# Rescheduling of the next batch's transition steps, the layer-1 chunk half rounding and splitting, and the layer-norm statistics in a hand-synchronised two-layer GNN kernel

A Trainium2 kernel in raw Bass, reviewed for correctness before it was run.

## The reference

~~~python
import numpy as np
import jax
import jax.numpy as jnp
def _softmax(x, axis=-1):
    return jax.nn.softmax(x, axis=axis)
def _gelu(x):
    return jax.nn.gelu(x, approximate=True)
def _silu(x):
    return jax.nn.silu(x)
def _sigmoid(x):
    return jax.nn.sigmoid(x)
def _layernorm(x, axis=-1, eps=1e-05):
    m = jnp.mean(x, axis=axis, keepdims=True)
    v = jnp.var(x, axis=axis, keepdims=True)
    return (x - m) / jnp.sqrt(v + eps)
def _scatter_add(tgt, idx, src, axis=0):
    return tgt.at[idx].add(src)
def _segment_sum(src, seg, n):
    return jax.ops.segment_sum(src, seg, n)
kernel_name = 'mk_adj_preln_d2_adj_r2_ffab6e'
def setup_inputs(seed: int=0):
    np.random.seed(seed)
    _w = jnp.asarray
    def _rec_inputs():
        import jax
        import jax.numpy as jnp
        _gk = jax.random.key(seed)
        x = -0.0002928 + 1 * jax.random.normal(jax.random.fold_in(_gk, 1), (8, 1024, 256), jnp.float32)
        _a = jax.random.bernoulli(jax.random.fold_in(_gk, 2), 0.00390625, (8, 1024, 1024))
        _a = jnp.logical_or(_a, jnp.swapaxes(_a, -1, -2))
        _a = jnp.logical_or(_a, jnp.eye(1024, dtype=bool))
        _af = _a.astype(jnp.float32)
        _af = _af * jax.random.uniform(jax.random.fold_in(_gk, 3), (8, 1024, 1024), jnp.float32, 0.05, 1)
        adj = _af
        return (x, adj)
    x, adj = _rec_inputs()
    def _L0_gnn_setup():
        import jax, jax.numpy as jnp
        import numpy as np
        B, N, DIN, DOUT, K = (4, 1024, 256, 256, 3)
        key = jax.random.key(seed)
        ks = jax.random.split(key, 8)
        X = jax.random.normal(ks[0], (B, N, DIN), dtype=jnp.float32)
        A = jax.random.uniform(ks[1], (B, N, N), dtype=jnp.float32)
        Wv = jax.random.normal(ks[2], (DIN, DOUT), dtype=jnp.float32) * 0.02
        bv = jax.random.normal(ks[3], (DOUT,), dtype=jnp.float32) * 0.02
        aw = jax.random.normal(ks[4], (2 * DOUT, 1), dtype=jnp.float32) * 0.05
        ab = jax.random.normal(ks[5], (1,), dtype=jnp.float32) * 0.05
        Wk = jax.random.normal(ks[6], (K, DIN, DOUT), dtype=jnp.float32) * 0.02
        bk = jax.random.normal(ks[7], (K, DOUT), dtype=jnp.float32) * 0.02
        return {'X': X, 'A': A, 'Wv': Wv, 'bv': bv, 'aw': aw, 'ab': ab, 'Wk': Wk, 'bk': bk}
    _L0_gnn_all = _L0_gnn_setup()
    _L0_gnn_in = {k: v for k, v in _L0_gnn_all.items() if k in ('Wv', 'bv', 'aw', 'ab', 'Wk', 'bk')}
    del _L0_gnn_all
    def _L1_gnn_setup():
        import jax, jax.numpy as jnp
        import numpy as np
        N = 4096
        F = 256
        C = 256
        key = jax.random.key(seed)
        k1, k2, k3 = jax.random.split(key, 3)
        X = jax.random.normal(k1, (1, N, F), dtype=jnp.float32)
        A = jax.random.uniform(k2, (1, N, N), dtype=jnp.float32)
        kernel = jax.random.normal(k3, (F, C), dtype=jnp.float32) * (1.0 / np.sqrt(F))
        bias = jnp.zeros((C,), dtype=jnp.float32)
        return {'X': X, 'A': A, 'kernel': kernel, 'bias': bias}
    _L1_gnn_all = _L1_gnn_setup()
    _L1_gnn_in = {k: v for k, v in _L1_gnn_all.items() if k in ('kernel', 'bias')}
    del _L1_gnn_all
    return {'x': x, 'adj': adj, 'L0_gnn_Wv': _L0_gnn_in['Wv'], 'L0_gnn_bv': _L0_gnn_in['bv'], 'L0_gnn_aw': _L0_gnn_in['aw'], 'L0_gnn_ab': _L0_gnn_in['ab'], 'L0_gnn_Wk': _L0_gnn_in['Wk'], 'L0_gnn_bk': _L0_gnn_in['bk'], 'L1_gnn_kernel': _L1_gnn_in['kernel'], 'L1_gnn_bias': _L1_gnn_in['bias']}
def reference(x, adj, L0_gnn_Wv, L0_gnn_bv, L0_gnn_aw, L0_gnn_ab, L0_gnn_Wk, L0_gnn_bk, L1_gnn_kernel, L1_gnn_bias):
    import jax
    import jax.numpy as jnp
    def _L0_gnn_ref(X, A, Wv, bv, aw, ab, Wk, bk):
        import jax, jax.numpy as jnp
        import numpy as np
        B, N, DIN, DOUT, K = (4, 1024, 256, 256, 3)
        d = Wv.shape[1]
        Xw = X @ Wv + bv
        sj = Xw @ aw[:d, 0]
        si = Xw @ aw[d:, 0]
        e = jax.nn.leaky_relu(sj[:, None, :] + si[:, :, None] + ab[0], negative_slope=0.2)
        alpha_matrix = A * jnp.exp(e)
        transition = alpha_matrix / (jnp.sum(alpha_matrix, axis=-1, keepdims=True) + 1e-12)
        H = jnp.zeros(X.shape[:-1] + (d,), dtype=X.dtype)
        Xk = X
        for k in range(Wk.shape[0]):
            H = H + Xk @ Wk[k] + bk[k]
            Xk = jnp.einsum('bij,bjd->bid', transition, Xk)
        return jax.nn.relu(H)
    def _L1_gnn_ref(X, A, kernel, bias):
        import jax, jax.numpy as jnp
        import numpy as np
        N = 4096
        F = 256
        C = 256
        Ah = A + jnp.eye(A.shape[-1], dtype=A.dtype)[None, :, :]
        dh = jax.lax.rsqrt(jnp.sum(Ah, axis=-1))
        An = dh[:, :, None] * Ah * dh[:, None, :]
        out = jnp.einsum('bnm,bmf,fc->bnc', An, X, kernel) + bias
        return jax.nn.relu(out)
    h = jnp.maximum(_layernorm(x, axis=-1), 0.0)
    x = x + _L0_gnn_ref(h, adj, L0_gnn_Wv, L0_gnn_bv, L0_gnn_aw, L0_gnn_ab, L0_gnn_Wk, L0_gnn_bk)
    h = jnp.maximum(_layernorm(x, axis=-1), 0.0)
    x = x + _L1_gnn_ref(h, adj, L1_gnn_kernel, L1_gnn_bias)
    return x
_drawn_inputs = setup_inputs
def setup_inputs(seed=0):
    import zlib
    import numpy as np
    out = dict(_drawn_inputs(seed))
    spreads = {'L1_gnn_bias': (0.0, 0.1)}
    factors = {'L0_gnn_Wv': 8.0, 'L0_gnn_bv': 27.023, 'L0_gnn_aw': 8.0}
    for name, (base, spread) in spreads.items():
        noise = np.random.default_rng([zlib.crc32(name.encode()), seed]).standard_normal(out[name].shape)
        drawn = base * np.exp(spread * noise) if base else spread * noise
        out[name] = jnp.asarray(drawn.astype(out[name].dtype))
    for name, factor in factors.items():
        out[name] = (out[name] * factor).astype(out[name].dtype)
    return out
~~~

## The kernel before

This version passed the check below.

Parts that the change does not touch are left out, as marked.

~~~python
import numpy as np
import concourse.bass as bass
from concourse import mybir
from contextlib import ExitStack
F32 = mybir.dt.float32
F32R = mybir.dt.float32r
ALU = mybir.AluOpType
ACT = mybir.ActivationFunctionType
def gnn_two_layers(nc, x, adj, adj_t, wv_t, bv, aw, ab, wk, bk, w_l1, bias_l1, out):
    B, N, D = x.shape
    P = 128
    NT = N // P
    KD = D // P
    NG = NT // 2
    NU = NT
    HJ = NT // 2
    HALVES = [(k, h) for k in range(NU + 1) for h in range(2)]
    T_D = {2: HALVES[0:1], 3: HALVES[1:2]}
    T_V = {-1: HALVES[2:3], 0: HALVES[3:4], 1: HALVES[4:5], 3: HALVES[5:6], 4: HALVES[6:7]}
    T_Z = {i: HALVES[7 + i:8 + i] for i in range(8)}
    T_U = {i: HALVES[15 + i:16 + i] for i in range(3)}
    T_U_DVE = T_U
    BEFORE_U = 15
    ROWS_U = {0: (0,), 1: (1,), 2: (2,), 3: (3, 4), 4: (5, 6), 5: (7,)}
    STATS_V = {0: (0,), 2: (1,)}
    STATS_U = {0: (2, 3), 1: (4,), 2: (5, 6), 3: (7,)}
    LOW_ON_POOL = (0, 1, 6)
    TS, RS = 2, 4
    PHASES = 3 * NT
    EPS_LN, EPS_ROW, SLOPE = 1e-5, 1e-12, 0.2
    ctx = ExitStack()
    with ctx:
        def sb(name, shape, dt=F32):
            return ctx.enter_context(nc.sbuf_tensor(name, shape, dt))
        def pb(name, shape):
            return ctx.enter_context(nc.psum_tensor(name, shape, F32))
        def sem(name):
            return ctx.enter_context(nc.semaphore(name))
        t_hi = sb("t_hi", [P, NT, NT, P], F32R)
        t_lo = sb("t_lo", [P, NT, NT, P], F32R)
        tg_a = sb("tg_a", [P, TS, 2, HJ, P])
        tg_e = sb("tg_e", [P, TS, 2, HJ, P])
        a_raw = sb("a_raw", [P, RS, N])
        a_hi = sb("a_hi", [P, 2, NT, P], F32R)
        a_lo = sb("a_lo", [P, 2, NT, P], F32R)
        wa_hi = sb("wa_hi", [P, KD, 2 * D], F32R)
        wa_lo = sb("wa_lo", [P, KD, 2 * D], F32R)
        wb_hi = sb("wb_hi", [P, KD, D + 2], F32R)
        wb_lo = sb("wb_lo", [P, KD, D + 2], F32R)
        wl_hi = sb("wl_hi", [P, KD, D], F32R)
        wl_lo = sb("wl_lo", [P, KD, D], F32R)
        vi_hi = sb("vi_hi", [P, KD, P], F32R)
        vi_lo = sb("vi_lo", [P, KD, P], F32R)
        h0 = sb("h0", [P, NT, D])
# ... lines 55 to 108 left out
        x_res_loaded = [sem(f"x_res_loaded{s}") for s in range(2)]
        tg_loaded = [sem(f"tg_loaded{s}") for s in range(TS)]
        raw_loaded = [sem(f"raw_loaded{s}") for s in range(RS)]
        stored = [sem(f"stored{s}") for s in range(2)]
        tp0_full, tp1_full = sem("tp0_full"), sem("tp1_full")
        si_full = sem("si_full")
        da_full, db_full, l1_full = sem("da_full"), sem("db_full"), sem("l1_full")
        acc_full = sem("acc_full")
        ht0_hi_done, ht1_hi_done = sem("ht0_hi_done"), sem("ht1_hi_done")
        ht0_ready, ht1_ready = sem("ht0_ready"), sem("ht1_ready")
        si_ready = sem("si_ready")
        g2_hi_done, g2_ready = sem("g2_hi_done"), sem("g2_ready")
        p0_ready = sem("p0_ready")
        score_done, leaky_done, e_ready = sem("score_done"), sem("leaky_done"), sem("e_ready")
        prod_ready = sem("prod_ready")
        t_hi_done, t_ready = sem("t_hi_done"), sem("t_ready")
# ... lines 125 to 129 left out
        weights_rounded = sem("weights_rounded")
        z_half_full = sem("z_half_full")
        stats_seen = sem("stats_seen")
        h0_ready, h1_ready = sem("h0_ready"), sem("h1_ready")
        v_tmp_done, x1_ready = sem("v_tmp_done"), sem("x1_ready")
        y_hi_done, y_ready = sem("y_hi_done"), sem("y_ready")
        diag_done = sem("diag_done")
        a_hi_done = [sem(f"a_hi_done{h}") for h in range(2)]
        a_ready = [sem(f"a_ready{h}") for h in range(2)]
        z_tmp_done, o_ready = sem("z_tmp_done"), sem("o_ready")
        x_v = x.rearrange("b (t p) d -> b p t d", p=P)
# ... lines 141 to 144 left out
        def t_view(t, u):
            cp, jh = u // 2, u % 2
            return t[:, 2 * cp:2 * cp + 2, jh * HJ:(jh + 1) * HJ, :]
        def a_half(part, i, h):
            return part[:, i % 2, h * HJ:(h + 1) * HJ].rearrange("p q i -> p (q i)")
        def load_t_unit(eng, b, u):
            eng.dma_start(tg_a[:, u % TS].rearrange("p s q i -> p (s q i)"),
                          adj_t[b, u // 2, u % 2].rearrange("p s c -> p (s c)")).then_inc(tg_loaded[u % TS], 16)
        def next_unit(b, u, last):
            if u + TS < NU:
                return b, u + TS
            return None if last else (b + 1, u + TS - NU)
        block = ctx.enter_context(nc.Block())
        @block.sync
        def _(sp):
# ... lines 160 to 169 left out
            def rows(b):
                for t in range(NT):
                    if t < RS:
                        sp.wait_ge(a_ready[1], b * NT + NT - RS + t + 1)
                    else:
                        sp.wait_ge(rows_done, b * NT + t - RS + 1)
                    sp.dma_start(a_raw[:, t % RS, :], adj_v[b, :, t]).then_inc(raw_loaded[t % RS], 16)
            def stores(b, i):
                sp.wait_ge(o_ready, b * NT + i + 1)
                sp.dma_start(out_v[b, :, i], o_tile[:, i % 2, :]).then_inc(stored[i % 2], 16)
            def load_chunk(b, i):
                if i < RS:
                    sp.wait_ge(rows_done, b * NT + NT - RS + i + 1)
                else:
                    sp.wait_ge(a_ready[1], b * NT + i - RS + 1 + NT)
                sp.dma_start(a_raw[:, i % RS, :].rearrange("p (h c) -> p h c", h=2),
                             chunk(adj_t, b, i)).then_inc(raw_loaded[i % RS], 16)
            def load_h0(b):
                sp.wait_ge(tp0_full, b * NG)
                sp.dma_start(h0[:, :, :], x_v[b]).then_inc(h0_loaded, 16)
            def batch(b, left):
                rows(b)
                for i in range(RS):
                    load_chunk(b, i)
                if left > 1:
                    load_h0(b + 2)
                for i in range(NT):
                    sp.wait_ge(x1_ready, b * NT + i + 1)
                    sp.dma_start(x_res[:, i % 2, :], x_v[b, :, i]).then_inc(x_res_loaded[i % 2], 16)
                for i in range(RS, NT):
                    load_chunk(b, i)
                    stores(b, i - RS)
                for i in range(NT - RS, NT):
                    stores(b, i)
            load_h0(1)
            with nc.sync.Fori(0, B - 3, 2) as b:
                batch(b, 2)
                batch(b + 1, 2)
            batch(B - 2, 1)
            batch(B - 1, 0)
            for s in range(2):
                sp.wait_ge(stored[s], 16 * (B * NT // 2 + 1))
        @block.gpsimd
        def _(pool):
            pool.sem_inc(a_ready[0], NT)
            pool.sem_inc(a_ready[1], NT)
            nc.gpsimd.memset(mhalf[:, :], -0.5)
            nc.gpsimd.memset(ident[:, :], 0.0).then_inc(ident_zero, 1)
            pool.wait_ge(ident_zero, 1)
            nc.gpsimd.affine_select(out=ident[:, :], in_=ident[:, :], compare_op=ALU.not_equal, fill=1.0,
                                    base=0, pattern=[[-1, P]], channel_multiplier=1).then_inc(ident_ready, 1)
            def power(dst, src, ready, count, done, c=slice(0, NT)):
                pool.wait_ge(ready, count)
                nc.gpsimd.tensor_tensor(dst[:, c], src[:, c], mhalf[:, c], ALU.pow).then_inc(done, 1)
            def g1_split(b, i):
                pool.wait_ge(g1_hi_done, b * NT + i + 1)
                nc.gpsimd.tensor_tensor(g1_lo[:, i, :], g1_tmp[:, i % 2, :], g1_hi[:, i, :].bitcast(F32),
                                        ALU.subtract).then_inc(g1_ready, 1)
            def a_split(b, i, halves=(0, 1)):
                for h in halves:
                    pool.wait_ge(a_hi_done[h], b * NT + i + 1)
                    nc.gpsimd.tensor_tensor(a_half(a_lo, i, h), a_raw[:, i % RS, h * N // 2:(h + 1) * N // 2],
                                            a_half(a_hi, i, h).bitcast(F32), ALU.subtract).then_inc(a_ready[h], 1)
            def t_low(b, u):
                pool.wait_ge(t_hi_done, b * NU + u + 1)
                nc.gpsimd.tensor_tensor(t_view(t_lo, u), tg_e[:, u % TS], t_view(t_hi, u).bitcast(F32),
                                        ALU.subtract).then_inc(t_ready, 1)
            def batch(b, last):
                for i in range(NT):
                    g1_split(b, i)
                    for k, half in T_U.get(i, ()):
                        if half == 1 and k - 1 in LOW_ON_POOL:
                            t_low(b, k - 1)
                    if i == 3 and not last:
                        power(rstd0, ve0, ve0_ready, b + 2, rstd0_ready)
                power(dh, row_a1, rows1_done, b + 1, dh_ready)
                a_split(b, 0)
                a_split(b, 1)
                for i in range(-1, NT):
                    if i % 2 and i > 0:
                        g = i // 2
                        power(rstd1, ve1, ve1_ready, b * NG + g + 1, rstd1_ready, slice(2 * g, 2 * g + 2))
                    for k, half in T_V.get(i, ()):
                        if half == 1 and k - 1 in LOW_ON_POOL and not last:
                            t_low(b + 1, k - 1)
                a_split(b, 2, (0,))
                a_split(b, 3, (0,))
                for i in range(NT):
                    if i + 2 < NT:
                        a_split(b, i + 2, (1,))
                    if 0 < i < NT - 3:
                        a_split(b, i + 3, (0,))
                    for k, half in T_Z.get(i, ()):
                        if half == 1 and k - 1 in LOW_ON_POOL and not last:
                            t_low(b + 1, k - 1)
            power(rstd0, ve0, ve0_ready, 1, rstd0_ready)
            for k, half in HALVES[:BEFORE_U]:
                if half == 1 and k - 1 in LOW_ON_POOL:
                    t_low(0, k - 1)
            with nc.gpsimd.Fori(0, B - 3, 2) as b:
                batch(b, False)
                batch(b + 1, False)
            batch(B - 2, False)
            batch(B - 1, True)
        @block.scalar
        def _(act):
            def transposed_hi(g, full, b, done):
                act.wait_ge(full, b * NG + g + 1)
                nc.scalar.activation(ht_hi[:, g % 2], tp[:, g % 2], ACT.Relu).then_inc(done, 1)
            def dense0(b, t):
                act.wait_ge(da_full, b * NT + t + 1)
                nc.scalar.copy(p1[:, t, :], da[:, t % 2, 0:D])
                nc.scalar.copy(g2_hi[:, t, 0:D], da[:, t % 2, D:2 * D]).then_inc(g2_hi_done, 1)
            def si_copy(b, g):
                act.wait_ge(si_full, b * NG + g + 1)
                nc.scalar.copy(si[:, g * 2 * P:(g + 1) * 2 * P], ps[:, 0:2 * P]).then_inc(si_ready, 1)
            def exponential(b, k):
                act.wait_ge(leaky_done, b * NU + k + 1)
                nc.scalar.activation(tg_e[:, k % TS], tg_e[:, k % TS], ACT.Exp).then_inc(e_ready, 1)
            def t_step(b, k, half, last, first=False, between=None):
                s = k % TS
                if half == 0 and k < NU:
                    if not (first and k < TS):
                        act.wait_ge(t_ready, b * NU + k - TS + 1)
                    c = slice(k // 2 * 2 * P, (k // 2 + 1) * 2 * P)
                    for q in range(HJ):
                        jt = k % 2 * HJ + q
                        ins = nc.scalar.activation(tg_e[:, s, :, q, :], si[:, c].rearrange("p (s i) -> p s i", s=2),
                                                   ACT.Identity, bias=sj[:, jt:jt + 1])
                    ins.then_inc(score_done, 1)
                exp_first = half == 1 and k == 1
                if exp_first:
                    exponential(b, k)
                if half == 1 and k > 0:
                    u = k - 1
                    if not first:
                        act.wait_ge(acc_full, (b - 1) * PHASES + NT + 2 * (u // 2) + 2)
                    act.wait_ge(prod_ready, b * NU + u + 1)
                    nc.scalar.copy(t_view(t_hi, u), tg_e[:, u % TS]).then_inc(t_hi_done, 1)
                    nxt = next_unit(b, u, last)
                    if nxt is not None:
                        load_t_unit(act, *nxt)
                if between is not None:
                    between()
                if half == 1 and k < NU and not exp_first:
                    exponential(b, k)
            def layer0_dense(b, between=lambda g: None):
                for g in range(NG):
                    if g + 1 < NG:
                        transposed_hi(g + 1, tp0_full, b, ht0_hi_done)
                    si_copy(b, g)
                    dense0(b, 2 * g)
                    dense0(b, 2 * g + 1)
                    between(g)
            def rows(b, t):
                act.wait_ge(raw_loaded[t % RS], 16 * (b * (2 * NT // RS) + t // RS + 1))
                nc.scalar.activation(a_raw[:, t % RS, :], a_raw[:, t % RS, :], ACT.Copy,
                                     accum_out=row_a[:, t:t + 1]).then_inc(rows_done, 1)
            def l1_scaled(b, t):
                act.wait_ge(l1_full, b * NT + t + 1)
                nc.scalar.activation(g1_hi[:, t, :], l1_bank[t % 4][:, 0:D], ACT.Copy,
                                     scale=dh[:, t:t + 1]).then_inc(y_hi_done, 1)
            def a_round(b, i, halves=(0, 1)):
                for h in halves:
                    if h == 0:
                        act.wait_ge(diag_done, b * NT + i + 1)
                    if i >= 2 and h == 0:
                        act.wait_ge(z_half_full, b * NT + i - 1)
                    elif i >= 2:
                        act.wait_ge(acc_full, b * PHASES + 2 * NT + i - 1)
                    nc.scalar.copy(a_half(a_hi, i, h), a_raw[:, i % RS, h * N // 2:(h + 1) * N // 2]).then_inc(a_hi_done[h], 1)
            def batch(b, last):
                for i in range(NT):
                    if i == NT - 1 and not last:
                        transposed_hi(0, tp0_full, b + 1, ht0_hi_done)
                    act.wait_ge(g1_tmp_ready, b * NT + i + 1)
                    nc.scalar.copy(g1_hi[:, i, :], g1_tmp[:, i % 2, :]).then_inc(g1_hi_done, 1)
                    for step in T_U.get(i, ()):
                        t_step(b, *step, last, first=True)
                    for t in ROWS_U.get(i, ()):
                        rows(b, t)
                def between(g):
                    if g == NG - 1:
                        a_round(b, 0)
                    if not last:
                        for step in T_D.get(g, ()):
                            t_step(b + 1, *step, False)
                if not last:
                    layer0_dense(b + 1, between)
                else:
                    between(NG - 1)
                for i in range(-1, NT):
                    if not last:
                        for step in T_V.get(i, ()):
                            t_step(b + 1, *step, False)
                    if i == -1:
                        a_round(b, 1)
                    if i == 6:
                        transposed_hi(0, tp1_full, b, ht1_hi_done)
                    if i == 7:
                        transposed_hi(1, tp1_full, b, ht1_hi_done)
                act.wait_ge(dh_ready, b + 1)
                for g in range(NG):
                    if g == NG - 1:
                        a_round(b, 2, (0,))
                        a_round(b, 3, (0,))
                    if g in (0, 2):
                        l1_scaled(b, 2 * g)
                        transposed_hi(g // 2 + 2, tp1_full, b, ht1_hi_done)
                    else:
                        l1_scaled(b, 2 * g)
                    l1_scaled(b, 2 * g + 1)
                for i in range(NT):
                    if i + 2 < NT:
                        a_round(b, i + 2, (1,))
                    def next_half():
                        if 0 < i < NT - 3:
                            a_round(b, i + 3, (0,))
                    if not last:
                        (step,) = T_Z[i]
                        t_step(b + 1, *step, False, between=next_half)
                    else:
                        next_half()
            transposed_hi(0, tp0_full, 0, ht0_hi_done)
            act.wait_ge(loaded_c, 16 * 8)
            load_t_unit(act, 0, 0)
            load_t_unit(act, 0, 1)
            for a in range(2):
                nc.scalar.copy(wa_hi[:, :, a * D:(a + 1) * D], wk_raw[:, a + 1])
            nc.scalar.copy(wb_hi[:, :, 0:D], wk_raw[:, 0])
            nc.scalar.copy(wl_hi[:, :, :], wk_raw[:, 3]).then_inc(weights_rounded, 1)
            def first_steps(g):
                for step in T_D.get(g, ()):
                    t_step(0, *step, False, first=True)
            layer0_dense(0, first_steps)
            for step in HALVES[2:BEFORE_U]:
                t_step(0, *step, False, first=True)
            with nc.scalar.Fori(0, B - 3, 2) as b:
                batch(b, False)
                batch(b + 1, False)
            batch(B - 2, False)
            batch(B - 1, True)
        @block.vector
        def _(dve):
            dve.sem_inc(z_tmp_done, 2)
            for s in range(2):
# ... lines 416 to 437 left out
            def norm(dst, src, t, mv, rstd, ready):
                nc.vector.tensor_scalar(dst, src, mv[:, t, 0:1], rstd[:, t:t + 1],
                                        ALU.subtract, ALU.mult).then_inc(ready, 1)
            def norm0(g):
                for t in (2 * g, 2 * g + 1):
                    norm(h0[:, t, :], h0[:, t, :], t, mv0, rstd0, h0_ready)
            def norm1(b, par, g):
                dve.wait_ge(rstd1_ready, b * NG + g + 1)
                if g >= 2:
                    dve.wait_ge(tp1_full, b * NG + g - 1)
                for s in range(2):
                    norm(h1[:, g % 2, s, :], p0[:, par, 2 * g + s, :], 2 * g + s, mv1, rstd1, h1_ready)
            def transposed_lo(g, hi_done, b, ready):
                dve.wait_ge(hi_done, b * NG + g + 1)
                nc.vector.scalar_tensor_tensor(out=ht_lo[:, g % 2], in0=tp[:, g % 2], scalar=0.0,
                                               in1=ht_hi[:, g % 2].bitcast(F32),
                                               op0=ALU.max, op1=ALU.subtract).then_inc(ready, 1)
            def dense0(b, par, t):
                dve.wait_ge(g2_hi_done, b * NT + t + 1)
                nc.vector.tensor_tensor(g2_lo[:, t, :], da[:, t % 2, D:2 * D], g2_hi[:, t, 0:D].bitcast(F32),
                                        ALU.subtract).then_inc(g2_ready, 1)
                dve.wait_ge(db_full, b * NT + t + 1)
                nc.vector.tensor_tensor(p0[:, par, t, :], db[:, 0:D], bk_sum[:, :], ALU.add)
                nc.vector.tensor_tensor(sj[:, t:t + 1], db[:, D:D + 1], cst[:, 1:2], ALU.add).then_inc(p0_ready, 1)
            def layer0_dense(b, par, between=lambda g: None):
                for g in range(NG):
                    if g + 1 < NG:
                        transposed_lo(g + 1, ht0_hi_done, b, ht0_ready)
                    if g + 2 < NG:
                        norm0(g + 2)
                    dense0(b, par, 2 * g)
                    dense0(b, par, 2 * g + 1)
                    between(g)
            def t_step(b, k, half):
                u, s = k - 1, (k - 1) % TS
                if half == 0 and k > 0:
                    dve.wait_ge(e_ready, b * NU + u + 1)
                    dve.wait_ge(tg_loaded[s], 16 * (b * (NU // TS) + u // TS + 1))
                    nc.vector.tensor_tensor(tg_e[:, s], tg_a[:, s], tg_e[:, s], ALU.mult).then_inc(prod_ready, 1)
                if half == 1 and k < NU:
                    dve.wait_ge(score_done, b * NU + k + 1)
                    e = tg_e[:, k % TS]
                    nc.vector.scalar_tensor_tensor(out=e, in0=e, scalar=SLOPE, in1=e,
                                                   op0=ALU.mult, op1=ALU.max).then_inc(leaky_done, 1)
                if half == 1 and k > 0 and u not in LOW_ON_POOL:
                    dve.wait_ge(t_hi_done, b * NU + u + 1)
                    nc.vector.tensor_tensor(t_view(t_lo, u), tg_e[:, s], t_view(t_hi, u).bitcast(F32),
                                            ALU.subtract).then_inc(t_ready, 1)
            def u_chunk(b, i):
                s = i % 2
                dve.wait_ge(acc_full, b * PHASES + i + 1)
                nc.vector.tensor_scalar_add(row_t[:, i:i + 1], acc[:, s, D:D + 1], EPS_ROW).then_inc(row_t_done, 1)
                dve.wait_ge(row_t_done, b * NT + i + 1)
                nc.vector.reciprocal(rinv[:, i:i + 1], row_t[:, i:i + 1]).then_inc(rinv_done, 1)
                dve.wait_ge(rinv_done, b * NT + i + 1)
                if i >= 2:
                    dve.wait_ge(g1_ready, b * NT + i - 1)
                nc.vector.scalar_tensor_tensor(out=g1_tmp[:, s, :], in0=acc[:, s, 0:D], scalar=rinv[:, i:i + 1],
                                               in1=p1[:, i, :], op0=ALU.mult, op1=ALU.add).then_inc(g1_tmp_ready, 1)
            def v_chunk(b, par, i):
                s, x1 = i % 2, p0[:, par, i, :]
                dve.wait_ge(acc_full, b * PHASES + NT + i + 1)
                nc.vector.scalar_tensor_tensor(out=x1, in0=acc[:, s, 0:D], scalar=rinv[:, i:i + 1],
                                               in1=x1, op0=ALU.mult, op1=ALU.add).then_inc(v_tmp_done, 1)
                dve.wait_ge(v_tmp_done, b * NT + i + 1)
                dve.wait_ge(x_res_loaded[s], 16 * (b * (NT // 2) + i // 2 + 1))
                nc.vector.scalar_tensor_tensor(out=x1, in0=x1, scalar=0.0, in1=x_res[:, s, :],
                                               op0=ALU.max, op1=ALU.add).then_inc(x1_ready, 1)
                if i == NT - 1:
                    transposed_lo(2, ht1_hi_done, b, ht1_ready)
                dve.wait_ge(x1_ready, b * NT + i + 3)
                ins = nc.vector.bn_stats(st1[:, i, :], x1)
                if i % 2:
                    ins.then_inc(stats1, 1)
            def diag(b, i):
                dve.wait_ge(raw_loaded[i % RS], 16 * (b * (2 * NT // RS) + NT // RS + i // RS + 1))
                blk = a_raw[:, i % RS, i * P:(i + 1) * P]
                nc.vector.tensor_tensor(blk, blk, ident[:, :], ALU.add).then_inc(diag_done, 1)
            def l1_low(b, t):
                dve.wait_ge(y_hi_done, b * NT + t + 1)
                nc.vector.scalar_tensor_tensor(out=g1_lo[:, t, :], in0=l1_bank[t % 4][:, 0:D], scalar=dh[:, t:t + 1],
                                               in1=g1_hi[:, t, :].bitcast(F32), op0=ALU.mult, op1=ALU.subtract)\
                    .then_inc(y_ready, 1)
            def z_chunk(b, par, i):
                s = i % 2
                dve.wait_ge(acc_full, b * PHASES + 2 * NT + i + 1)
                nc.vector.scalar_tensor_tensor(out=z_tmp[:, s, :], in0=acc[:, s, 0:D], scalar=dh[:, i:i + 1],
                                               in1=bias1[:, :], op0=ALU.mult, op1=ALU.add).then_inc(z_tmp_done, 1)
# ... lines 526 to 529 left out
            def batch(b, par, left):
                last = left == 0
                for i in range(NT):
                    if i == NT - 1 and not last:
                        transposed_lo(0, ht0_hi_done, b + 1, ht0_ready)
                    u_chunk(b, i)
                    for step in T_U_DVE.get(i, ()):
                        t_step(b, *step)
                    if not last:
                        for t in STATS_U.get(i, ()):
                            stats0_of(t)
                        if i == 3:
# ... lines 542 to 546 left out
                def between(g):
# ... lines 548 to 550 left out
                    else:
                        diag(b, g - 1)
                    if not last:
                        for step in T_D.get(g, ()):
                            t_step(b + 1, *step)
                if not last:
                    layer0_dense(b + 1, 1 - par, between)
                else:
                    for g in range(NG):
                        between(g)
                diag(b, 3)
                if not last:
                    for step in T_V[-1]:
                        t_step(b + 1, *step)
                for i in range(NT):
                    if i == 6:
                        transposed_lo(0, ht1_hi_done, b, ht1_ready)
                    v_chunk(b, par, i)
                    if i == NT - 1:
                        l1_low(b, 0)
                    if i % 2:
                        moments(b * NG + i // 2 + 1, st1, mv1, ve1, stats1, mean1, ve1_ready, (i - 1, i))
                    elif i > 0:
                        norm1(b, par, i // 2 - 1)
                    if i == 6:
                        transposed_lo(1, ht1_hi_done, b, ht1_ready)
                    if not last:
                        for step in T_V.get(i, ()):
                            t_step(b + 1, *step)
                    if left > 1:
                        if i == 0:
                            dve.wait_ge(h0_loaded, 16 * (b + 3))
                        for t in STATS_V.get(i, ()):
                            stats0_of(t)
                l1_low(b, 1)
                l1_low(b, 2)
                norm1(b, par, NG - 1)
                l1_low(b, 3)
                l1_low(b, 4)
                transposed_lo(3, ht1_hi_done, b, ht1_ready)
                for t in range(5, NT):
                    l1_low(b, t)
                for i in range(NT):
                    z_chunk(b, par, i)
                    if 0 < i < NT - 3:
                        diag(b, i + 3)
                    if not last:
                        for step in T_Z.get(i, ()):
                            t_step(b + 1, *step)
            dve.wait_ge(h0_loaded, 16)
            for t in range(NT):
                stats0_of(t)
            moments0(1)
            dve.wait_ge(rstd0_ready, 1)
            norm0(0)
            norm0(1)
            transposed_lo(0, ht0_hi_done, 0, ht0_ready)
            dve.wait_ge(loaded_c, 16 * 8)
            nc.vector.memset(g2_hi[:, :, D:D + 2].bitcast(F32), 1.0)
            nc.vector.memset(wb_hi[:, :, D + 1:D + 2].bitcast(F32), 0.0)
            nc.vector.memset(wb_lo[:, :, D + 1:D + 2].bitcast(F32), 0.0)
            nc.vector.tensor_tensor(bk_sum[:, :], bk_raw[:, 0, :], bk_raw[:, 1, :], ALU.add)
            for k in range(KD):
                ins = nc.vector.tensor_copy(bv_r[:, k, :], bv_s[:, k:k + 1].to_broadcast([P, P]))
            then(ins)
            nc.vector.tensor_tensor(bk_sum[:, :], bk_sum[:, :], bk_raw[:, 2, :], ALU.add)
            dve.wait_ge(weights_rounded, 1)
            for a in range(2):
                nc.vector.tensor_tensor(wa_lo[:, :, a * D:(a + 1) * D], wk_raw[:, a + 1],
                                        wa_hi[:, :, a * D:(a + 1) * D].bitcast(F32), ALU.subtract)
            nc.vector.tensor_tensor(wb_lo[:, :, 0:D], wk_raw[:, 0], wb_hi[:, :, 0:D].bitcast(F32), ALU.subtract)
            nc.vector.tensor_tensor(wl_lo[:, :, :], wk_raw[:, 3], wl_hi[:, :, :].bitcast(F32),
                                    ALU.subtract).then_inc(weights_ready, 1)
            dve.wait_ge(v_ready, 1)
            then(nc.vector.tensor_copy(v_s[:, :, :], db[:, 0:2 * (KD + 1)].rearrange("p (k c) -> p k c", c=2)))
            nc.vector.tensor_tensor(cst[:, 0:1], v_s[:, KD, 0:1], v_s[:, KD, 1:2], ALU.add)
            nc.vector.tensor_copy(wb_hi[:, :, D:D + 1], v_s[:, 0:KD, 0:1])
# ... lines 628 to 631 left out
            nc.vector.tensor_tensor(wb_lo[:, :, D:D + 1], v_s[:, 0:KD, 0:1], wb_hi[:, :, D:D + 1].bitcast(F32),
                                    ALU.subtract)
            for k in range(KD):
                ins = nc.vector.tensor_tensor(vi_lo[:, k, :], v_s[:, k, 1:2].to_broadcast([P, P]),
                                              vi_hi[:, k, :].bitcast(F32), ALU.subtract)
            ins.then_inc(weights_ready, 1)
            def first_steps(g):
                for step in T_D.get(g, ()):
                    t_step(0, *step)
            layer0_dense(0, 0, first_steps)
            for step in HALVES[2:BEFORE_U]:
                t_step(0, *step)
            dve.wait_ge(h0_loaded, 32)
            for tiles in STATS_V.values():
                for t in tiles:
                    stats0_of(t)
# ... lines 648 to 653 left out
        def _(pe):
# ... lines 655 to 660 left out
            def split_product(dst, n, pairs):
                for c, (l_hi, l_lo, r_hi, r_lo) in enumerate(pairs):
                    for a, (l, r) in enumerate(((l_hi, r_hi), (l_hi, r_lo), (l_lo, r_hi))):
                        ins = nc.tensor.matmul(dst[:, 0:n], l, r, start=(c == 0 and a == 0),
                                               stop=(c == len(pairs) - 1 and a == 2))
                return ins
            def ht(part, g, k, s):
# ... lines 668 to 691 left out
            def layer1_dense(b, g, last):
                pe.wait_ge(ht1_ready, b * NG + g + 1)
                for s in range(2):
                    t = 2 * g + s
                    if t >= 4:
                        pe.wait_ge(y_ready, b * NT + t - 3)
                    elif t == 2:
                        pe.wait_ge(p0_ready, b * NT + (NT if last else 2 * NT))
                    elif t == 3:
                        pe.wait_ge(si_ready, b * NG + (NG if last else 2 * NG))
                    elif not last:
                        pe.wait_ge(g2_ready, b * NT + 2 * NT + t - 1)
                    split_product(l1_bank[t % 4], D, [(ht(ht_hi, g, k, s), ht(ht_lo, g, k, s), wl_hi[:, k, :],
                                                     wl_lo[:, k, :]) for k in range(KD)]).then_inc(l1_full, 1)
            def accumulate(b, i, read, before, ready, n, lhs, rhs, tiles=range(NT)):
                s = i % 2
                if tiles[0] > 0:
                    pass
                elif i >= 2:
                    pe.wait_ge(read, b * NT + i - 1 + 2 * (read is z_tmp_done))
                elif before is z_tmp_done:
                    pe.wait_ge(before, b * NT + i + 1)
                else:
                    pe.wait_ge(before, b * NT + NT + i - 1)
                for jt in tiles:
                    if ready is not None and i == 0:
                        pe.wait_ge(ready, b * NT + jt + 1)
                    if lhs is of_a and jt % HJ == 0:
                        pe.wait_ge(a_ready[jt // HJ], b * NT + NT + i + 1)
                    l_hi, l_lo = lhs(i, jt)
                    r_hi, r_lo = rhs(jt)
                    nc.tensor.matmul(acc[:, s, 0:n], l_hi, r_hi, start=(jt == 0), stop=False)
                    nc.tensor.matmul(acc[:, s, 0:D], l_hi, r_lo, start=False, stop=False)
                    ins = nc.tensor.matmul(acc[:, s, 0:n], l_lo, r_hi, start=False, stop=(jt == NT - 1))
                    if lhs is of_a and jt == HJ - 1:
                        ins.then_inc(z_half_full, 1)
                if tiles[-1] == NT - 1:
                    ins.then_inc(acc_full, 1)
            def of_t(i, jt):
                return t_hi[:, i, jt, :], t_lo[:, i, jt, :]
            def of_a(i, jt):
                return a_hi[:, i % 2, jt, :], a_lo[:, i % 2, jt, :]
            def batch(b, last):
                pe.wait_ge(g2_ready, b * NT + NT)
                for i in range(NT):
                    if i % 2 == 0:
                        pe.wait_ge(t_ready, b * NU + i + 2)
                    accumulate(b, i, g1_tmp_ready, z_tmp_done, None, D + 2, of_t, lambda jt: (g2_hi[:, jt, :], g2_lo[:, jt, :]))
                    if i == NT - 2 and not last:
                        layer0_transposes(b + 1, 0)
                if not last:
                    layer0_dense(b + 1)
                for i in range(NT):
# ... lines 745 to 778 left out
            batch(B - 2, False)
            batch(B - 1, True)
def kernel(x, adj, L0_gnn_Wv, L0_gnn_bv, L0_gnn_aw, L0_gnn_ab, L0_gnn_Wk, L0_gnn_bk, L1_gnn_kernel, L1_gnn_bias):
    import concourse.bacc as bacc
    from concourse.bass_utils import run_bass_kernel_spmd
    x, adj = np.asarray(x), np.asarray(adj)
    B, N, D = x.shape
    P = 128
# ... lines 787 to 804 left out
    args = [nc.dram_tensor(k, a.shape, mybir.dt.from_np(a.dtype), kind="ExternalInput").ap()
            for k, a in arrays.items()]
    out = nc.dram_tensor("out_dram", (B, N, D), F32, kind="ExternalOutput").ap()
# ... lines 808 to 811 left out
~~~

## The change

The change moves work between the slots of the V and Z phases so that the engines wait on each other less. Step (1,1) of the next batch's transition matrix moves one V slot later, and chunk 1's rounding fills the slot it leaves. Half 1 of chunk 3 is rounded and split one Z slot earlier, driven by the tables `A_FIRST` and `A_THEN` that ScalarE and GpSimd share. The special early exponential for k == 1 is dropped, VectorE takes the first Z step's low part after `z_chunk(1)`, and the row statistics are spread differently over V and U.

~~~diff
--- before.py
+++ after.py
@@ -15,16 +15,18 @@
     NU = NT
     HJ = NT // 2
     HALVES = [(k, h) for k in range(NU + 1) for h in range(2)]
     T_D = {2: HALVES[0:1], 3: HALVES[1:2]}
-    T_V = {-1: HALVES[2:3], 0: HALVES[3:4], 1: HALVES[4:5], 3: HALVES[5:6], 4: HALVES[6:7]}
+    T_V = {-1: HALVES[2:3], 1: HALVES[3:4], 2: HALVES[4:5], 3: HALVES[5:6], 4: HALVES[6:7]}
     T_Z = {i: HALVES[7 + i:8 + i] for i in range(8)}
     T_U = {i: HALVES[15 + i:16 + i] for i in range(3)}
     T_U_DVE = T_U
     BEFORE_U = 15
     ROWS_U = {0: (0,), 1: (1,), 2: (2,), 3: (3, 4), 4: (5, 6), 5: (7,)}
-    STATS_V = {0: (0,), 2: (1,)}
-    STATS_U = {0: (2, 3), 1: (4,), 2: (5, 6), 3: (7,)}
+    STATS_V = {0: (0, 1), 5: (2,)}
+    STATS_U = {0: (3,), 1: (4,), 2: (5, 6), 3: (7,)}
+    A_FIRST = {i: (i + 2, 1) for i in (0, 2, 3, 4, 5)} | {1: (4, 0)}
+    A_THEN = {0: (3, 1)} | {i: (i + 3, 0) for i in (2, 3, 4)}
     LOW_ON_POOL = (0, 1, 6)
     TS, RS = 2, 4
     PHASES = 3 * NT
     EPS_LN, EPS_ROW, SLOPE = 1e-5, 1e-12, 0.2
@@ -224,13 +226,12 @@
             def g1_split(b, i):
                 pool.wait_ge(g1_hi_done, b * NT + i + 1)
                 nc.gpsimd.tensor_tensor(g1_lo[:, i, :], g1_tmp[:, i % 2, :], g1_hi[:, i, :].bitcast(F32),
                                         ALU.subtract).then_inc(g1_ready, 1)
-            def a_split(b, i, halves=(0, 1)):
-                for h in halves:
-                    pool.wait_ge(a_hi_done[h], b * NT + i + 1)
-                    nc.gpsimd.tensor_tensor(a_half(a_lo, i, h), a_raw[:, i % RS, h * N // 2:(h + 1) * N // 2],
-                                            a_half(a_hi, i, h).bitcast(F32), ALU.subtract).then_inc(a_ready[h], 1)
+            def a_split(b, i, h):
+                pool.wait_ge(a_hi_done[h], b * NT + i + 1)
+                nc.gpsimd.tensor_tensor(a_half(a_lo, i, h), a_raw[:, i % RS, h * N // 2:(h + 1) * N // 2],
+                                        a_half(a_hi, i, h).bitcast(F32), ALU.subtract).then_inc(a_ready[h], 1)
             def t_low(b, u):
                 pool.wait_ge(t_hi_done, b * NU + u + 1)
                 nc.gpsimd.tensor_tensor(t_view(t_lo, u), tg_e[:, u % TS], t_view(t_hi, u).bitcast(F32),
                                         ALU.subtract).then_inc(t_ready, 1)
@@ -242,24 +243,23 @@
                             t_low(b, k - 1)
                     if i == 3 and not last:
                         power(rstd0, ve0, ve0_ready, b + 2, rstd0_ready)
                 power(dh, row_a1, rows1_done, b + 1, dh_ready)
-                a_split(b, 0)
-                a_split(b, 1)
+                for i, h in ((0, 0), (0, 1), (1, 0), (1, 1)):
+                    a_split(b, i, h)
                 for i in range(-1, NT):
                     if i % 2 and i > 0:
                         g = i // 2
                         power(rstd1, ve1, ve1_ready, b * NG + g + 1, rstd1_ready, slice(2 * g, 2 * g + 2))
                     for k, half in T_V.get(i, ()):
                         if half == 1 and k - 1 in LOW_ON_POOL and not last:
                             t_low(b + 1, k - 1)
-                a_split(b, 2, (0,))
-                a_split(b, 3, (0,))
-                for i in range(NT):
-                    if i + 2 < NT:
-                        a_split(b, i + 2, (1,))
-                    if 0 < i < NT - 3:
-                        a_split(b, i + 3, (0,))
+                a_split(b, 2, 0)
+                a_split(b, 3, 0)
+                for i in range(NT):
+                    for halves in (A_FIRST, A_THEN):
+                        if i in halves:
+                            a_split(b, *halves[i])
                     for k, half in T_Z.get(i, ()):
                         if half == 1 and k - 1 in LOW_ON_POOL and not last:
                             t_low(b + 1, k - 1)
             power(rstd0, ve0, ve0_ready, 1, rstd0_ready)
@@ -282,11 +282,8 @@
                 nc.scalar.copy(g2_hi[:, t, 0:D], da[:, t % 2, D:2 * D]).then_inc(g2_hi_done, 1)
             def si_copy(b, g):
                 act.wait_ge(si_full, b * NG + g + 1)
                 nc.scalar.copy(si[:, g * 2 * P:(g + 1) * 2 * P], ps[:, 0:2 * P]).then_inc(si_ready, 1)
-            def exponential(b, k):
-                act.wait_ge(leaky_done, b * NU + k + 1)
-                nc.scalar.activation(tg_e[:, k % TS], tg_e[:, k % TS], ACT.Exp).then_inc(e_ready, 1)
             def t_step(b, k, half, last, first=False, between=None):
                 s = k % TS
                 if half == 0 and k < NU:
                     if not (first and k < TS):
@@ -296,11 +293,8 @@
                         jt = k % 2 * HJ + q
                         ins = nc.scalar.activation(tg_e[:, s, :, q, :], si[:, c].rearrange("p (s i) -> p s i", s=2),
                                                    ACT.Identity, bias=sj[:, jt:jt + 1])
                     ins.then_inc(score_done, 1)
-                exp_first = half == 1 and k == 1
-                if exp_first:
-                    exponential(b, k)
                 if half == 1 and k > 0:
                     u = k - 1
                     if not first:
                         act.wait_ge(acc_full, (b - 1) * PHASES + NT + 2 * (u // 2) + 2)
@@ -310,10 +304,11 @@
                     if nxt is not None:
                         load_t_unit(act, *nxt)
                 if between is not None:
                     between()
-                if half == 1 and k < NU and not exp_first:
-                    exponential(b, k)
+                if half == 1 and k < NU:
+                    act.wait_ge(leaky_done, b * NU + k + 1)
+                    nc.scalar.activation(tg_e[:, s], tg_e[:, s], ACT.Exp).then_inc(e_ready, 1)
             def layer0_dense(b, between=lambda g: None):
                 for g in range(NG):
                     if g + 1 < NG:
                         transposed_hi(g + 1, tp0_full, b, ht0_hi_done)
@@ -328,17 +323,16 @@
             def l1_scaled(b, t):
                 act.wait_ge(l1_full, b * NT + t + 1)
                 nc.scalar.activation(g1_hi[:, t, :], l1_bank[t % 4][:, 0:D], ACT.Copy,
                                      scale=dh[:, t:t + 1]).then_inc(y_hi_done, 1)
-            def a_round(b, i, halves=(0, 1)):
-                for h in halves:
-                    if h == 0:
-                        act.wait_ge(diag_done, b * NT + i + 1)
-                    if i >= 2 and h == 0:
-                        act.wait_ge(z_half_full, b * NT + i - 1)
-                    elif i >= 2:
-                        act.wait_ge(acc_full, b * PHASES + 2 * NT + i - 1)
-                    nc.scalar.copy(a_half(a_hi, i, h), a_raw[:, i % RS, h * N // 2:(h + 1) * N // 2]).then_inc(a_hi_done[h], 1)
+            def a_round(b, i, h):
+                if h == 0:
+                    act.wait_ge(diag_done, b * NT + i + 1)
+                if i >= 2 and h == 0:
+                    act.wait_ge(z_half_full, b * NT + i - 1)
+                elif i >= 2:
+                    act.wait_ge(acc_full, b * PHASES + 2 * NT + i - 1)
+                nc.scalar.copy(a_half(a_hi, i, h), a_raw[:, i % RS, h * N // 2:(h + 1) * N // 2]).then_inc(a_hi_done[h], 1)
             def batch(b, last):
                 for i in range(NT):
                     if i == NT - 1 and not last:
                         transposed_hi(0, tp0_full, b + 1, ht0_hi_done)
@@ -349,9 +343,10 @@
                     for t in ROWS_U.get(i, ()):
                         rows(b, t)
                 def between(g):
                     if g == NG - 1:
-                        a_round(b, 0)
+                        a_round(b, 0, 0)
+                        a_round(b, 0, 1)
                     if not last:
                         for step in T_D.get(g, ()):
                             t_step(b + 1, *step, False)
                 if not last:
@@ -361,31 +356,32 @@
                 for i in range(-1, NT):
                     if not last:
                         for step in T_V.get(i, ()):
                             t_step(b + 1, *step, False)
-                    if i == -1:
-                        a_round(b, 1)
+                    if i == 0:
+                        a_round(b, 1, 0)
+                        a_round(b, 1, 1)
                     if i == 6:
                         transposed_hi(0, tp1_full, b, ht1_hi_done)
                     if i == 7:
                         transposed_hi(1, tp1_full, b, ht1_hi_done)
                 act.wait_ge(dh_ready, b + 1)
                 for g in range(NG):
                     if g == NG - 1:
-                        a_round(b, 2, (0,))
-                        a_round(b, 3, (0,))
+                        a_round(b, 2, 0)
+                        a_round(b, 3, 0)
                     if g in (0, 2):
                         l1_scaled(b, 2 * g)
                         transposed_hi(g // 2 + 2, tp1_full, b, ht1_hi_done)
                     else:
                         l1_scaled(b, 2 * g)
                     l1_scaled(b, 2 * g + 1)
                 for i in range(NT):
-                    if i + 2 < NT:
-                        a_round(b, i + 2, (1,))
+                    if i in A_FIRST:
+                        a_round(b, *A_FIRST[i])
                     def next_half():
-                        if 0 < i < NT - 3:
-                            a_round(b, i + 3, (0,))
+                        if i in A_THEN:
+                            a_round(b, *A_THEN[i])
                     if not last:
                         (step,) = T_Z[i]
                         t_step(b + 1, *step, False, between=next_half)
                     else:
@@ -467,9 +463,9 @@
                         norm0(g + 2)
                     dense0(b, par, 2 * g)
                     dense0(b, par, 2 * g + 1)
                     between(g)
-            def t_step(b, k, half):
+            def t_step(b, k, half, low=True):
                 u, s = k - 1, (k - 1) % TS
                 if half == 0 and k > 0:
                     dve.wait_ge(e_ready, b * NU + u + 1)
                     dve.wait_ge(tg_loaded[s], 16 * (b * (NU // TS) + u // TS + 1))
@@ -478,8 +474,12 @@
                     dve.wait_ge(score_done, b * NU + k + 1)
                     e = tg_e[:, k % TS]
                     nc.vector.scalar_tensor_tensor(out=e, in0=e, scalar=SLOPE, in1=e,
                                                    op0=ALU.mult, op1=ALU.max).then_inc(leaky_done, 1)
+                if low:
+                    t_low(b, k, half)
+            def t_low(b, k, half):
+                u, s = k - 1, (k - 1) % TS
                 if half == 1 and k > 0 and u not in LOW_ON_POOL:
                     dve.wait_ge(t_hi_done, b * NU + u + 1)
                     nc.vector.tensor_tensor(t_view(t_lo, u), tg_e[:, s], t_view(t_hi, u).bitcast(F32),
                                             ALU.subtract).then_inc(t_ready, 1)
@@ -591,13 +591,16 @@
                 for t in range(5, NT):
                     l1_low(b, t)
                 for i in range(NT):
                     z_chunk(b, par, i)
+                    if i == 1 and not last:
+                        for step in T_Z[0]:
+                            t_low(b + 1, *step)
                     if 0 < i < NT - 3:
                         diag(b, i + 3)
                     if not last:
-                        for step in T_Z.get(i, ()):
-                            t_step(b + 1, *step)
+                        for step in T_Z[i]:
+                            t_step(b + 1, *step, low=i > 0)
             dve.wait_ge(h0_loaded, 16)
             for t in range(NT):
                 stats0_of(t)
             moments0(1)
~~~

## The check

The check is the build for the chip, then a run in the instruction-level simulator with its race detector on. The run must end, and the outputs must be finite and agree with the reference within bounds. The ways it can end:

A. it passes
B. a data race: two accesses to the same memory (SBUF, PSUM or DRAM) that nothing orders, a PSUM bank conflict among them
C. a semaphore race: a wait that different increments can meet, or an increment or clear that is not ordered with a wait and can change what the wait sees
D. deadlock or hang: instructions wait on each other for ever, whether the build finds the cycle, the simulator stops, or the run times out
E. NaN or inf turns up in an output or on the way
F. wrong values: finite, but they differ from the reference by more than the check allows
G. a read of memory that was never written or still holds another tile's data, or an access out of bounds
H. the build refuses the kernel: no space, an operand or instruction that the hardware rules do not allow, or a check of the builder such as low-precision accumulation
I. the chip stops the program with an error

## The review, before the run

Constants: NT = NU = 8, NG = 4, RS = 4, TS = 2. `HALVES[2k+h]` is step (k, h).

**Table coverage.** The new `T_V` still hands out `HALVES[2..6]` once each and in order. `T_Z` covers 7–14 and `T_U` covers 15–17. VectorE indexes `T_V[-1]` directly, and that key remains. Safe.

**Chunk halves.**
- The tables give i=0: (2,1),(3,1); i=1: (4,0); i=2: (4,1),(5,0); i=3: (5,1),(6,0); i=4: (6,1),(7,0); i=5: (7,1).
- With (0,·), (1,·), (2,0), (3,0) issued earlier, every half appears once, each half's chunks ascend, and (i,0) always precedes (i,1). ScalarE and GpSimd follow the same order, so `a_hi_done[h]` and `a_ready[h]` still count chunks.
- Half 1 has no `diag_done` wait of its own and relies on (i,0) coming first on ScalarE, which holds.

**a_hi / a_lo reuse.** The moved `a_round(b, 3, 1)` waits for `acc_full` at `b * PHASES + 2 * NT + 2`, which is Z chunk 1, the last reader of slot 1. `a_round(b, 4, 0)` waits for `z_half_full` at b*8+3, which is chunk 2's first half. The split follows through `a_hi_done`.

**a_raw reuse.** `load_chunk(7)` waits for `a_ready[1]` at b*8+12, which only `a_split(3,1)` can supply. `a_split(3,0)` is earlier in GpSimd order.

**Delayed low part (least trusted).**
- VectorE skips u=2 at Z i=0 and does it after `z_chunk(1)`. It waits `t_hi_done` ≥ b'*8+3, which ScalarE signals at i=0 before its `between`.
- The data stays put: ScalarE rewrites `tg_e[:, 0]` only in (4,0), behind `t_ready` ≥ b'*8+3, which is exactly u=2.
- There is no cycle. PE's Z chunk 1 needs `y_ready` and chunk 1's `a_ready`, neither of which follows this step. ScalarE's exp(3) waits on chunk 1 and on the leaky step VectorE did at i=0. VectorE's (4,0) then has its `e_ready`. ScalarE's `a_round(4,0)` waits for `diag(b, 4)`, which follows the low part and needs only chunk 0 released.
- Later slots keep the pattern: diag 5, 6 and 7 at i=2, 3 and 4, with chunk 3's halves already split.

**t_ready from two engines.** GpSimd signals u=0, 1, 6 and VectorE the rest. u=2 cannot overtake u=1, since its `t_hi_done` follows ScalarE's (3,0), which waited for u=1. u=3 follows u=2 on VectorE. There are still eight increments per batch. The u=6/u=7 arrangement is unchanged.

**V phase.**
- ScalarE (1,1) at i=1 waits for V chunk 1 through `acc_full` b*24+10, and for `prod_ready` from VectorE's T_V[-1] step.
- Its exp then waits for the leaky step, which VectorE does at i=1 after `v_chunk(1)`.
- GpSimd does `power` for g=0 and then `t_low(0)`. ScalarE (2,0) at i=2 waits for that, and VectorE (2,0) needs exp(1) and the load of unit 1.
- `a_round(b, 1, ·)` at i=0 needs diag 1, done during the dense phase. No loop of waits.

**Removed early exp.** Slots 0 and 1 of `tg_e` are distinct, and the t_hi copy does not depend on exp(1). In the prologue, `prod_ready` 1 comes from VectorE (1,0), which needs exp(0) and the load of unit 0.

**Statistics.** V takes tiles 0, 1, 2 and U takes 3–7, so all eight are covered in ascending order. The prologue iterates `STATS_V.values()` and matches. The `h0_loaded` wait is at i=0, before the first use. `moments0` stays after tile 7. The body of `stats0_of` is not shown, but its call order and total are unchanged.

**Last batch.** `next_half()` still runs, and the deferred low part is guarded by `not last`.

**Memory, build, numerics.** No buffer, shape, dtype or PSUM bank changes, and the arithmetic is identical. In `t_step`, `s` equals the removed helper's `k % TS`. `t_low` is defined before the first call of `t_step`.

Chances: A 0.91, B 0.02, C 0.02, D 0.03, E 0.002, F 0.008, G 0.003, H 0.005, I 0.002.

Forecast: A

## The result

The version passed the check.

## Which parts matter

Each of these was run through the same check:

- the change without its part at lines 228 to 261 (from `def a_split(b, i, halves=(0, 1)):`) of the kernel before: passed the check
- the change without its part at lines 286 to 315 (from `def exponential(b, k):`) of the kernel before: passed the check

## Why

**GpSimd's chunk order does not change.** Expanding the loops gives the same order of halves before and after: (0,0), (0,1), (1,0), (1,1), (2,0), (3,0), (2,1), (3,1), (4,0), (4,1), (5,0), (5,1), (6,0), (6,1), (7,0), (7,1). No `T_Z` step makes GpSimd issue `t_low`, because its half-1 steps have k = 3, 4, 5, 6 and `LOW_ON_POOL` needs k = 1, 2 or 7. With the new `T_V` in place, the part at lines 228 to 261 therefore emits the same instructions in its old form and in its new one. The run without it passed, as that predicts, so it tests nothing new.

**What really moves.** ScalarE's V-phase order is also unchanged apart from the exponential: step (1,0), chunk 1's rounding, then (1,1). Putting the rounding under `if i == 0:` moves nothing, since no ScalarE work lies between. The real moves are these:
- VectorE's (1,1) and (2,0) each go one V chunk later.
- GpSimd's `t_low(0)` goes behind the first `power` of `rstd1`.
- ScalarE rounds (3,1) inside Z step 0, and (4,0) ahead of the score of unit 4.
- VectorE delays the low part of unit 2.
- The statistics tiles are redistributed.

**Delayed low part.** Let b' = b + 1. `t_low(b + 1, *step)` reads `tg_e[:, 0]` later than before, and ScalarE's score for k = 4 overwrites that slot. The score waits for `t_ready` at `b * NU + k - TS + 1`, that is b'*8 + 3. Unit 2 must supply that third increment. Unit 1 comes first, because ScalarE's (3,0) waited for b'*8 + 2 before unit 2's `t_hi_done`. Unit 3 comes after unit 2 on VectorE. In the prologue, where no `diag` comes between, a lower threshold, or a score placed ahead of that wait, would have let ScalarE overwrite data still to be read.

**No cycle in the first two Z trips.**
- On ScalarE, trip 0 runs round (2,1), the `t_hi` copy of unit 2, round (3,1), then the exponential of 3. Trip 1 begins with round (4,0).
- On VectorE, trip 0 runs `z_chunk` 0 and the leaky step of 3. Trip 1 runs `z_chunk` 1, the low part, `diag` 4, then the product of unit 3.
- ScalarE's (3,1) waits for `acc_full` at b*24 + 18, which is Z chunk 1. PE starts that chunk without any Z-phase VectorE work, since `read` is awaited only for `i >= 2`.
- ScalarE's (4,0) waits for `diag` 4 and for `z_half_full` of chunk 2, for which PE awaits `z_chunk` 0 and nothing later on VectorE. VectorE's low part ahead of `diag` 4 needs only the `t_hi` copy, which ScalarE has already passed.

A near slip would be to put (4,0) ahead of step (3,1) on ScalarE. ScalarE would then wait for `diag` 4, while VectorE, ahead of `diag` 4, waited for the `t_hi` copy behind ScalarE's wait. That is a deadlock by reading; not run.

**The removed early exponential.** In (1,1) the copy of unit 0 needs `prod_ready` from VectorE's (1,0). The exponential of 1 needs the leaky step. VectorE does both without waiting for either ScalarE instruction, so either order is free of a cycle. The run that kept the old code at lines 286 to 315 passed too, which agrees.

**V phase on GpSimd.** `power` for g = 0 needs VectorE's `moments` at i = 1, which precedes VectorE's (1,1). `t_low(0)` follows it and releases ScalarE's (2,0).

**Not settled.** No run isolates the delayed low part, the `T_V` move, the new ScalarE Z order or the statistics. The bodies of `stats0_of` and `moments` are not printed. All three runs that passed contain them together, so none tells them apart.

## On a chip

Nothing shown was run on a chip. The Trainium skill's page "SBUF — State Buffer" says a VectorE instruction with two SBUF inputs contends with a GpSimd instruction that reads SBUF, and the one that starts second blocks, so the moved subtractions may change the timing there. By that page this costs time; whether the new schedule is faster is left open.

## The review in hindsight

The forecast of A was right. The deciding step was the delayed low part: "ScalarE rewrites `tg_e[:, 0]` only in (4,0), behind `t_ready` ≥ b'*8+3, which is exactly u=2." The review then showed why neither unit 1 nor unit 3 could disturb that count, and followed ScalarE and VectorE through the first two Z trips to exclude a cycle.

The review did not note that two of the intended moves leave the emitted order as it was: the split of half 1 of chunk 3 "one Z slot earlier" and chunk 1's rounding filling a vacated slot. The rounding of that half does move on ScalarE. Expanding the old and new loops shows that GpSimd's order of halves is identical, and that ScalarE's V order differs only in the exponential. Comparing the emitted streams first would have narrowed the review to the few moves that are real. The verdict is unaffected.

## What to carry to other kernels

When a schedule table changes, expand the old and new loops into one instruction list per engine and compare them; here the rewritten GpSimd loops emit the chunk splits in the same order, and the run without them passed as expected. For work that really moves later, find the next writer of the buffer it reads and check that the awaited count can be reached only after that work. When two engines increment one semaphore, show that no wait on it can be met by different increments.
